# A change to a kernel

A Trainium2 kernel in Tile for eight cores. Each change is traced through the code before it is run; then its result is given, and at the end why.

## The inputs

From the reference program:

~~~python
kernel_name = 'mk_macaron_d1_jaxref_r8_aa2826'
_drawn_inputs = setup_float32
def setup_float32(seed: int=0):
    np.random.seed(seed)
    _w = jnp.asarray
    def _L0_attn_setup():
        import jax, jax.numpy as jnp
        import numpy as np
        from math import sqrt
        ROPE_BASE = 6000.0
        def _rope_tables(seq_len, rope_dim, dtype):
            inv_freq = 1.0 / ROPE_BASE ** (jnp.arange(0, rope_dim, 2, dtype=jnp.float32) / rope_dim)
            t = jnp.arange(seq_len, dtype=jnp.float32)
            freqs = jnp.outer(t, inv_freq)
            emb = jnp.concatenate([freqs, freqs], axis=-1)
            return (jnp.cos(emb).astype(dtype), jnp.sin(emb).astype(dtype))
        def _rotate_half(x):
            x1, x2 = jnp.split(x, 2, axis=-1)
            return jnp.concatenate([-x2, x1], axis=-1)
        key = jax.random.key(0)
        k1, k2, k3 = jax.random.split(key, 3)
        B, S, D = (2, 256, 128)
        H, DK = (16, 64)
        x = jax.random.normal(k1, (B, S, D), dtype=jnp.float32)
        W_qkv = jax.random.normal(k2, (3, H, DK, D), dtype=jnp.float32) * 0.02
        W_o = jax.random.normal(k3, (D, H * DK), dtype=jnp.float32) * 0.02
        return {'x': x, 'W_qkv': W_qkv, 'W_o': W_o}
    _L0_attn_in = _L0_attn_setup()
    def _L0_ffn_setup():
        import jax, jax.numpy as jnp
        import numpy as np
        B, S, D, H, DOUT, E, K = (4, 256, 128, 128, 128, 8, 2)
        key = jax.random.key(0)
        k1, k2, k3, k4 = jax.random.split(key, 4)
        x = jax.random.normal(k1, (B, S, D), dtype=jnp.float32)
        Wr = jax.random.normal(k2, (D, E), dtype=jnp.float32) * 0.02
        Wi = jax.random.normal(k3, (E, D, H), dtype=jnp.float32) * 0.02
        Wo = jax.random.normal(k4, (E, H, DOUT), dtype=jnp.float32) * 0.02
        return {'x': x, 'Wr': Wr, 'Wi': Wi, 'Wo': Wo}
    _L0_ffn_in = _L0_ffn_setup()
    _d = {'L0_attn_x': _L0_attn_in['x'], 'L0_attn_W_qkv': _L0_attn_in['W_qkv'], 'L0_attn_W_o': _L0_attn_in['W_o'], 'L0_ffn_Wr': _L0_ffn_in['Wr'], 'L0_ffn_Wi': _L0_ffn_in['Wi'], 'L0_ffn_Wo': _L0_ffn_in['Wo']}
    _x0 = _d['L0_attn_x']
    _d['L0_attn_x'] = jax.random.normal(jax.random.fold_in(jax.random.key(0), 1), (16, 512, 128), dtype=_x0.dtype)
    del _x0
    return _d
def setup_float32(seed=0):
    import zlib
    import numpy as np
    out = dict(_drawn_inputs(seed))
    spreads = {}
    factors = {'L0_attn_W_qkv': 3.395,
     'L0_attn_W_o': 3.444,
     'L0_ffn_Wr': 5.525,
     'L0_ffn_Wi': 4.832,
     'L0_ffn_Wo': 4.82}
    for name, (base, spread) in spreads.items():
        noise = np.random.default_rng([zlib.crc32(name.encode()), seed]).standard_normal(out[name].shape)
        drawn = base * np.exp(spread * noise) if base else spread * noise
        out[name] = jnp.asarray(drawn.astype(out[name].dtype))
    for name, factor in factors.items():
        out[name] = (out[name] * factor).astype(out[name].dtype)
    return out
def setup_inputs():
    return {k: jnp.asarray(v).astype(jnp.bfloat16) for k, v in setup_float32(0).items()}
~~~

## The kernel

This version passes the check below. Parts that the changes do not touch are left out, as marked.

~~~python
import ml_dtypes
import numpy as np
import concourse.bass as bass
import concourse.tile as tile
from concourse import mybir
BF = mybir.dt.bfloat16
F32 = mybir.dt.float32
ACTF = mybir.ActivationFunctionType
ALU = mybir.AluOpType
AX = mybir.AxisListType
S = 512
D = 128
H = 16
DK = 64
E = 8
B = 2
NU = 4
UT = 256
ROPE_BASE = 6000.0
HP = {'OTq', 'OMq', 'F2q', 'f2qr', 'f2qs', 'OT', 'OM', 'F2h', 'f2s', 'f2rb'}
W = (9,1,1,1,1,8,2,3)
SAFE = 1.0e-25
ENG = mybir.EngineType
KEEP = (1,0,0,0)
KEEPQ = (1,0)
def input_shard_spec():
    return {"L0_attn_x": (("core_a", "core_b", "hbm"), None, None)}
def _rope_table():
# ... lines 29 to 32 left out
    emb = np.concatenate([freqs, freqs], axis=-1)
    cos, sin = np.cos(emb).T, np.sin(emb).T.copy()
    sin[: rope_dim // 2] *= -1.0
    cos4, sin4 = np.tile(cos, (4, 1)), np.tile(sin, (4, 1))
# ... lines 37 to 41 left out
class K:
    def __init__(self, tc, ins, outs):
        self.tc, self.nc, self.ins, self.out = tc, tc.nc, ins, outs[0]
    def run(self):
        tc, nc = self.tc, self.nc
        nc.scalar.preload_act_table_set("natural_log_exp_and_others")
        with (
            tc.sbuf_pool(name="per", bufs=1) as per,
            tc.sbuf_pool(name="wk", bufs=2) as wk,
            tc.tile_pool(name="dr", bufs=1, space=bass.MemoryType.DRAM) as dr,
            tc.psum_pool(name="ps", bufs=2) as ps,
        ):
            self.per, self.wk, self.ps, self.dr = per, wk, ps, dr
            every = per.tile([128, NU, 8, 2 * D], BF, name="every")
            self.every = every
            self.flags = per.tile([128, 8, 1], F32, name="flags")
            with tc.collective(
                replica_groups=[list(range(8))],
                shared_outs=[every[:], self.flags[:]],
                sems=NU + 2,
            ) as cc:
                self.cc = cc
# ... lines 64 to 67 left out
                while n < 40:
                    k = 2 if n < 12 else 1
                    if k == 2:
                        self.Aquad(n // 8, n % 8)
                    elif n < 24:
                        self.Apair(n // 8, n % 8)
                    else:
                        self.Aq(n // 8 - 3, n % 8)
                    for i in range(n, n + k):
                        for f, *a in sched.get(i, []):
                            if f.__name__ in HP:
                                with tc.high_priority():
                                    f(*a)
                            else:
                                f(*a)
                    n += k
                self.flushA()
                self.guard()
                self.OTq(1, 1)
                self.OMq(1)
                self.F2q(1)
                c = self.ctx["F2q", 1]
                self.ffn_router(c)
                self.products(c, 0, big=False, act=4)
                self.ffn_sum(c, 0, 1)
                self.sendq(1)
                for u in range(3):
                    cc.wait_inc(cc.sems[u], 16, acquire=[every[:, u]])
# ... lines 96 to 99 left out
    def store(self):
        nc = self.nc
        for u in range(NU):
            b, hf = u // 2, u % 2
            for t in range(2):
                dst = self.out.rearrange("(r b) (h t p) d -> b h t p r d", b=B, h=2, t=2)[b, hf, t]
                nc.sync.dma_start(out=dst, in_=self.every[:, u, :, t * D : (t + 1) * D])
    def guard(self):
        nc, wk = self.nc, self.wk
        rcs = self.rcs[:].rearrange("p u m a b -> p (u m a b)")
        chk = wk.tile([128, 128], F32, name="chk", bufs=1)
        ok = wk.tile([128, 1], F32, name="ok", bufs=1)
        self.okc = wk.tile([128, 1], F32, name="okc", bufs=1)
        ones = self.per.tile([128, 128], F32, name="ones")
        nc.gpsimd.memset(ones[:], 1.0)
        nc.vector.tensor_scalar(chk[:], rcs, SAFE, None, ALU.is_ge)
        nc.vector.scalar_tensor_tensor(chk[:], rcs, 1.0 / SAFE, chk[:], ALU.is_le, ALU.mult)
        nc.vector.tensor_reduce(ok[:], chk[:], axis=AX.X, op=ALU.min)
        p = self.ps.tile([128, 1], F32, name="ok_p", tag="o", bufs=2)
        nc.tensor.matmul(p[:], ones[:], ok[:], start=True, stop=True)
        nc.vector.tensor_copy(self.okc[:], p[:])
        self.cc.remote_dma_broadcast_einops(
            self.flags[:], self.okc[:], remote_sem=self.cc.sems[NU + 1], repeat="R p f -> S p R f"
        )
        self.cc.wait_inc(self.cc.sems[NU + 1], 16, acquire=[self.flags[:]])
        tot = wk.tile([128, 1], F32, name="tot", bufs=1)
        nc.vector.reduce_sum(tot[:], self.flags[:].rearrange("p r o -> p (r o)"), axis=AX.X)
        self.toti = wk.tile([128, 1], mybir.dt.int32, name="toti", bufs=1)
        nc.vector.tensor_copy(self.toti[:], tot[:])
    def fallback(self):
        nc, tc = self.nc, self.tc
        n_ok = nc.values_load(self.toti[0:1, 0:1], min_val=0, max_val=1024)
        with tc.If(n_ok < 1024):
            for u in range(NU):
                self.LTs(u)
                self.LTx(u)
                for g in range(4):
                    self.QKa(u, g)
                    self.QKn(u, g)
                if u % 2 == 1:
                    for v in (u - 1, u):
                        self.ats[v] = self.wk.tile([128, 2, H, DK], BF, name="at", bufs=3)
# ... lines 142 to 144 left out
                        for k in range(4):
                            self.OT(v, k)
                        self.OM(v)
            with tc.collective(
                replica_groups=[list(range(8))], shared_outs=[self.every[:]], sems=NU
            ) as cc:
                self.cc = cc
                for u in range(NU):
                    self.F2h(u)
                    c = self.ctx["F2", u]
                    self.ffn_router(c)
                    for t in range(2):
                        self.products(c, t, big=False)
                    self.ffn_sum(c, 0, 2)
                    self.send(u)
                for u in range(NU):
                    cc.wait_inc(cc.sems[u], 16, acquire=[self.every[:, u]])
            self.store()
    def attend(self, u, h, qt):
        nc, wk = self.nc, self.wk
# ... lines 165 to 171 left out
                    src[u][j : j + 32, i, 0, qt * 128 : qt * 128 + 128],
                    src[2 * b + kt // 2][j : j + 32, i, 1, (kt % 2) * 128 : (kt % 2) * 128 + 128],
                    start=src is self.rot,
                    stop=src is self.nop,
                    tile_position=(j, 0),
                )
        sf = wk.tile([128, 4, 128], F32, name="sf", tag="yprod1", bufs=4)
        nc.scalar.activation(sf[:, 0:nk], s[:, 0:nk], ACTF.Copy, scale=0.125)
        nc.gpsimd.affine_select(
            sf[:, nk - 1], sf[:, nk - 1], [[-1, 128]], ALU.is_ge, -3.0e38, base=0, channel_multiplier=1
        )
        mx = wk.tile([128, 1], F32, name="fmx", bufs=2)
        nc.vector.tensor_reduce(
            mx[:], sf[:, 0:nk].rearrange("p a b -> p (a b)"), axis=AX.X, op=ALU.max
        )
        nc.vector.tensor_scalar(mx[:], mx[:], -1.0, None, ALU.mult)
        pe = wk.tile([128, 4, 128], BF, name="pe", tag="yprod2", bufs=4)
        nc.scalar.activation(pe[:, 0:nk], sf[:, 0:nk], ACTF.Exp, bias=mx[:])
        tp = self.w_ps([128, 4, 128], BF, name="ft_p")
        for kt in range(nk):
            nc.tensor.transpose(tp[:, kt], pe[:, kt], self.ident[:])
        pT = wk.tile([128, 4, 128], BF, name="pT", tag="yprod2", bufs=4)
        nc.vector.tensor_copy(pT[:, 0:nk], tp[:, 0:nk])
        o = self.ps.tile([128, DK + 1], F32, name="fo_p", tag="o", bufs=2)
        for kt in range(nk):
            nc.tensor.matmul(
                o[:], pT[:, kt], self.V[2 * b + kt // 2][:, kt % 2, h], start=kt == 0, stop=kt == nk - 1
            )
        rc = wk.tile([128, 1], F32, name="frc", bufs=2)
        nc.vector.reciprocal(rc[:], o[:, DK : DK + 1])
        nc.vector.tensor_scalar(self.ats[u][:, qt, h], o[:, 0:DK], rc[:], None, ALU.mult)
    def prologue(self):
        self.ctx = {}
        with self.tc.manual_schedule(engines={ENG.PE, ENG.Activation, ENG.DVE}):
            self.head()
    def head(self):
        nc, wk = self.nc, self.wk
        self.warm(W[0])
        xin = self.x[:].rearrange("p b t d -> p (b t) d")
        xTb = self.per.tile([128, 8, D], BF, name="xTb1")
        g = self.per.tile([128, 8, E], F32, name="g8")
        st = wk.tile([128, 8, 6], F32, name="bnst")
        mv = wk.tile([128, 8, 2], F32, name="bnmv")
        rs = self.per.tile([128, 8], F32, name="rs8")
        c = dict(nt=8, xin=xin, xTb=xTb, g=g, prods={}, xo=[x[:] for x in self.x1])
        self.ctx["F1"] = c
        cb = [None, None]
        def xt(b):
            p = self.w_ps([128, 4, D], BF, name="xT_p")
            for t in range(4 * b, 4 * b + 4):
                nc.tensor.transpose(p[:, t - 4 * b], xin[:, t], self.ident[:])
                nc.vector.bn_stats(st[:, t], xin[:, t])
            nc.scalar.copy(xTb[:, 4 * b : 4 * b + 4], p[:])
            for t in range(4 * b, 4 * b + 4):
                nc.vector.bn_aggr(mv[:, t], st[:, t])
        def logits(b):
            lp = self.ps.tile([128, 4, E], F32, name="lg_p", tag="o", bufs=2)
            for t in range(4 * b, 4 * b + 4):
                nc.tensor.matmul(lp[:, t - 4 * b], xTb[:, t], self.wrh[:], start=True, stop=False)
                nc.tensor.matmul(lp[:, t - 4 * b], xTb[:, t], self.wrl[:], start=False, stop=True)
            r = rs[:, 4 * b : 4 * b + 4]
            nc.scalar.activation(r, mv[:, 4 * b : 4 * b + 4, 1], ACTF.Ln, bias=self.eps[:])
            nc.scalar.activation(r, r, ACTF.Exp, scale=-0.5)
            lg = wk.tile([128, 4, E], F32, name="lg4")
            nc.vector.tensor_copy(lg[:], lp[:])
            cb[b] = dict(nt=4, lg=lg, rs=r, gout=g[:, 4 * b : 4 * b + 4])
        xt(0)
        self.weights_router()
# ... lines 240 to 242 left out
        wiT = self.per.tile([128, E, D], BF, name="wiT")
        for e in range(E):
            nc.tensor.matmul(p[:, e], self.wi[:, e], self.cent[:], start=True, stop=True)
        nc.scalar.copy(wiT[:, 0:4], p[:, 0:4])
        nc.scalar.copy(wiT[:, 4:8], p[:, 4:8])
        self.ffn_router(cb[0])
        xt(1)
        self.warm(W[2])
        self.wall = self.per.tile([128, E, D], BF, name="wall")
        q = self.s_ps([128, E, D], name="wall_p")
        for e in range(E):
            nc.tensor.matmul(q[:, e], wiT[:, e], self.wo[:, e], start=True, stop=True)
        nc.scalar.copy(self.wall[:, 0:4], q[:, 0:4])
        nc.scalar.copy(self.wall[:, 4:8], q[:, 4:8])
        self.warm(W[3])
        wq0 = self.transpose8(self.wq_raw[0], "wq_p")
        self.products(c, 0, big=True)
        self.products(c, 1, big=True, act=4)
        self.weights_qk(0, wq0)
        self.weights_qk(1)
        logits(1)
        self.warm(W[4])
        self.ffn_sum(c, 0, 2)
        self.warm(W[5])
        self.LTs(0)
        self.LTx(0)
        self.warm(W[6])
        self.QKa(0, 0, big=True)
        self.QKn(0, 0)
        self.weights_v()
        self.warm(W[7])
        self.ffn_router(cb[1])
        self.VV(0, 0)
        self.VV(0, 1)
    def schedule(self):
        QKa, QKn, V, relay = self.QKa, self.QKn, self.VV, self.relayout
        OT, OM, LTs, LTx = self.OT, self.OM, self.LTs, self.LTx
        c1 = self.ctx["F1"]
        d = {}
        def at(n, *steps):
            d.setdefault(n, []).extend(steps)
        def qk(u, g):
            QKa(u, g)
            QKn(u, g)
        def f1g(t):
            self.gated(c1, t)
            self.gated(c1, t + 1)
        def f1s1(t):
            self.ffn_sum(c1, t, 2)
        def f1s(t):
            self.ffn_sum2(c1, t, 2)
        def f2rb(u):
            self.ffn_router(self.ctx["F2", u])
        def f2g(u):
            for t in range(2):
                self.products(self.ctx["F2", u], t, big=False, act=4 if u == 0 else 0)
        def f2s(u):
            self.ffn_sum(self.ctx["F2", u], 0, 2)
            self.send(u)
        F2h = self.F2h
        def f1p():
            self.products(c1, 2, big=False)
            self.products(c1, 3, big=False, act=4)
        at(0, (qk, 0, 1), (f1p,), (self.bcast_gates, c1, 4))
        at(1, (qk, 0, 2), (f1s1, 2), (LTs, 1))
        at(2, (LTx, 1), (qk, 0, 3), (relay, 0, 1), (f1g, 4))
        at(3, (qk, 1, 0), (f1s, 4))
        at(4, (V, 1, 0), (qk, 1, 1), (V, 1, 1), (LTs, 2))
        at(5, (qk, 1, 2), (f1g, 6))
        at(6, (qk, 1, 3), (relay, 1, 1), (f1s, 6))
        at(7, (LTx, 2), (LTs, 3), (self.weights_o,))
        at(8, (qk, 2, 0), (LTx, 3))
        at(9, (qk, 2, 1), (relay, 2, 0))
        at(9, (V, 2, 0), (V, 2, 1))
        at(10, (qk, 2, 2))
        at(11, (qk, 2, 3), (relay, 2, 1))
        at(12, (qk, 3, 0), (OT, 0, 0), (OT, 0, 1))
        at(13, (qk, 3, 1), (relay, 3, 0), (V, 3, 0))
        at(14, (qk, 3, 2), (V, 3, 1), (OT, 0, 2), (OT, 0, 3))
        at(15, (qk, 3, 3), (relay, 3, 1), (OM, 0))
        at(16, (F2h, 0))
        at(17, (OT, 1, 0), (OT, 1, 1))
        at(18, (OT, 1, 2), (OT, 1, 3), (f2rb, 0), (OM, 1))
        at(19, (f2g, 0), (F2h, 1))
        at(20, (f2s, 0))
        at(21, (f2rb, 1))
        at(22, (f2g, 1))
        def f2qg(t):
            self.products(self.ctx["F2q", t], 0, big=False)
        def f2qs(t):
            self.ffn_sum(self.ctx["F2q", t], 0, 1)
            self.sendq(t)
        def f2qr(t):
            self.ffn_router(self.ctx["F2q", t])
        at(23, (f2s, 1))
        at(24, (OT, 2, 0), (OT, 2, 1))
        at(25, (OT, 2, 2), (OT, 2, 3), (OM, 2))
        at(26, (F2h, 2))
        at(27, (f2rb, 2))
        at(28, (f2g, 2))
        at(30, (f2s, 2))
        at(32, (self.OTq, 0, 0), (self.OTq, 0, 1), (self.OMq, 0))
        at(33, (self.F2q, 0))
        at(34, (f2qr, 0))
        at(35, (f2qg, 0))
        at(36, (f2qs, 0))
        at(38, (self.OTq, 1, 0))
        return d
    def F2q(self, q):
        nc, wk = self.nc, self.wk
        if q == 0:
            self.res[3] = wk.tile([128, 2, D], BF, name="res")
        xin = self.x2[3][:, q : q + 1]
        p = self.w_ps([128, D], name="xTq_p")
        nc.tensor.transpose(p[:], xin[:, 0], self.identf[:])
        xTb = wk.tile([128, 1, D], BF, name="xTbq")
        xTf = wk.tile([128, D], F32, name="xTfq")
        nc.scalar.copy(xTf[:], p[:])
        nc.vector.tensor_copy(xTb[:, 0], p[:])
        lp = self.w_ps([128, E], name="lgq_p")
        nc.tensor.matmul(lp[:], xTf[:], self.wrf[:], start=True, stop=True)
        mv, rs = self.stats([xin[:, 0]], 1)
        lg = wk.tile([128, 1, E], F32, name="lg1")
        nc.vector.tensor_copy(lg[:, 0], lp[:])
        self.ctx["F2q", q] = dict(
            nt=1, xin=xin, xTb=xTb, lg=lg, prods={}, rs=rs, xo=[self.res[3][:, q : q + 1]]
        )
    def F2h(self, u):
        nc, wk = self.nc, self.wk
        self.res[u] = wk.tile([128, 2, D], BF, name="res")
        xin = self.x2[u][:]
        p = self.w_ps([128, 2, D], name="xTf_p")
        for t in range(2):
            nc.tensor.transpose(p[:, t], xin[:, t], self.identf[:])
        xTb = wk.tile([128, 2, D], BF, name="xTb")
        xTf = wk.tile([128, 2, D], F32, name="xTf")
        nc.scalar.copy(xTf[:], p[:])
        nc.gpsimd.tensor_copy(xTb[:], xTf[:])
        lp = self.w_ps([128, 2, E], name="lg_p")
        for t in range(2):
            nc.tensor.matmul(lp[:, t], xTf[:, t], self.wrf[:], start=True, stop=True)
        mv, rs = self.stats([xin[:, t] for t in range(2)], 2)
        lg = wk.tile([128, 2, E], F32, name="lg2")
        nc.vector.tensor_copy(lg[:], lp[:])
        self.ctx["F2", u] = dict(
            nt=2, xin=xin, xTb=xTb, lg=lg, prods={}, rs=rs, xo=[self.res[u][:]]
        )
    def w_ps(self, shape, dt=F32, name="w"):
        return self.ps.tile(shape, dt, name=name, tag="w", bufs=2)
    def s_ps(self, shape, dt=F32, name="sb"):
        return self.ps.tile(shape, dt, name=name, tag="s", bufs=2)
    def loads(self):
        nc, per, ins = self.nc, self.per, self.ins
        self.x = per.tile([128, B, 4, D], BF, name="x")
        xin = ins["L0_attn_x"].rearrange("b (t p) d -> p b t d", p=128)
        nc.sync.dma_start(out=self.x[:, 0], in_=xin[:, 0])
        self.wr = per.tile([128, E], BF, name="wr")
        nc.sync.dma_start(out=self.wr[:], in_=ins["L0_ffn_Wr"][:, :])
        nc.sync.dma_start(out=self.x[:, 1], in_=xin[:, 1])
        self.wi = per.tile([128, E, D], BF, name="wi")
        nc.scalar.dma_start(out=self.wi[:], in_=ins["L0_ffn_Wi"].rearrange("e d h -> d e h"))
        self.wo = per.tile([128, E, D], BF, name="wo")
        nc.scalar.dma_start(out=self.wo[:], in_=ins["L0_ffn_Wo"].rearrange("e h d -> h e d"))
        self.wq_raw = [self.wk.tile([128, 8, D], BF, name="wq_raw", tag="xg", bufs=4) for _ in range(3)]
# ... lines 407 to 410 left out
        self.tab = per.tile([128, 2, 2, UT], BF, name="tab")
        nc.sync.dma_start(out=self.tab[:].rearrange("p a b c -> p (a b c)"), in_=tab[:, :])
        nc.sync.dma_start(out=self.wq_raw[2][:], in_=wq[:, 2])
        self.wout_raw = per.tile([128, 8, D], BF, name="wout_raw")
# ... lines 415 to 417 left out
        self.identf = per.tile([128, 128], F32, name="identf")
        nc.gpsimd.memset(self.identf[:], 1.0)
        nc.gpsimd.affine_select(
            self.identf[:], self.identf[:], [[1, 128]], ALU.is_equal, 0.0, base=0, channel_multiplier=-1
        )
        self.zero = per.tile([128, 512], BF, name="zero")
        nc.vector.memset(self.zero[:], 0.0)
        self.wm = self.ps.tile([128, 512], F32, name="warm_p", tag="o", bufs=2)
        self.ident = per.tile([128, 128], BF, name="ident")
        nc.vector.tensor_copy(self.ident[:], self.identf[:])
        self.cent = per.tile([128, 128], BF, name="cent")
        nc.vector.tensor_scalar(self.cent[:], self.identf[:], 1.0 / 128.0, None, ALU.subtract)
        self.x1 = [per.tile([128, 2, D], F32, name=f"x1_{u}") for u in range(NU)]
        self.x2 = [per.tile([128, 2, D], F32, name=f"x2_{u}") for u in range(NU)]
        self.rcs = per.tile([128, NU, 8, 2, 2], F32, name="rcs")
        self.eps = per.tile([128, 1], F32, name="eps")
        nc.vector.memset(self.eps[:], 1e-5)
        self.rep = per.tile([128, 8, 8], F32, name="rep")
        nc.gpsimd.memset(self.rep[:], 3.0e38)
        self.rot, self.nop = {}, {}
        self.F = [per.tile([128, 8, 2, UT], BF, name=f"F{u}") for u in range(NU)]
        self.Z = [
            [self.dr.tile([2, 128, 2, 2 * UT], BF, name=f"Z{u}_{k}") for k in range(2)]
            for u in range(NU)
        ]
        self.V = [per.tile([128, 2, H, DK + 1], BF, name=f"V{u}") for u in range(NU)]
        for u in range(NU):
            nc.gpsimd.memset(self.V[u][:, :, :, DK : DK + 1], 1.0)
        self.xT, self.xh, self.ats, self.aT, self.res, self.pend = {}, {}, {}, {}, {}, []
    def warm(self, n):
        for _ in range(n):
            self.nc.tensor.matmul(
                self.wm[:], self.zero[:, 0:128], self.zero[:], start=True, stop=True
            )
    def transpose8(self, src3, name):
        p = self.w_ps([128, 8, 128], BF, name=name)
        for i in range(8):
            self.nc.tensor.transpose(p[:, i], src3[:, i], self.ident[:])
        return p
    def weights_router(self):
        nc, per = self.nc, self.per
        p = self.w_ps([128, E], name="wr_p")
        nc.tensor.matmul(p[:], self.cent[:], self.wr[:], start=True, stop=True)
        self.wrf = per.tile([128, E], F32, name="wrf")
        nc.vector.tensor_copy(self.wrf[:], p[:])
        self.wrh = per.tile([128, E], BF, name="wrh")
        nc.vector.tensor_copy(self.wrh[:], self.wrf[:])
        self.wrl = per.tile([128, E], BF, name="wrl")
        nc.vector.tensor_tensor(self.wrl[:], self.wrf[:], self.wrh[:], ALU.subtract)
    def weights_qk(self, q, p=None):
        nc, per = self.nc, self.per
# ... lines 469 to 472 left out
        w = per.tile([128, 2, H * 32], BF, name=f"wQ{q}")
        pv = p[:].rearrange("d j (h z l) -> d z j h l", z=2, l=4)
        for z in range(2):
            nc.scalar.copy(w[:, z].rearrange("d (h l j) -> d j h l", j=8, l=4), pv[:, z])
        wP = per.tile([128, H, 2, 16], BF, name=f"wP{q}")
        wv = w[:, 0].rearrange("d (h z k) -> d h z k", h=H, z=2)
        for z in range(2):
            nc.gpsimd.tensor_copy(wP[:, :, z], wv[:, :, 1 - z])
        self.wQ.append(w)
        self.wP.append(wP)
    def weights_v(self):
        p = self.transpose8(self.wq_raw[2], "wv_p")
        self.wV = self.per.tile([128, H * DK], BF, name="wV")
        self.nc.scalar.copy(self.wV[:].rearrange("d (p j) -> d j p", j=8), p[:])
    def weights_o(self):
        p = self.transpose8(self.wout_raw, "wout_p")
        self.wOT = self.per.tile([128, 8, D], BF, name="wOT")
        self.nc.scalar.copy(self.wOT[:], p[:])
    def stats(self, xt, nt):
        nc, wk = self.nc, self.wk
        st = wk.tile([128, 8, 6], F32, name="bnst")
        mv = wk.tile([128, 8, 2], F32, name="bnmv")
        rs = wk.tile([128, 8], F32, name="rs", bufs=4)
        for t in range(nt):
            nc.vector.bn_stats(st[:, t], xt[t])
        for t in range(nt):
            nc.vector.bn_aggr(mv[:, t], st[:, t])
        nc.scalar.activation(rs[:, 0:nt], mv[:, 0:nt, 1], ACTF.Ln, bias=self.eps[:])
        nc.scalar.activation(rs[:, 0:nt], rs[:, 0:nt], ACTF.Exp, scale=-0.5)
        return mv, rs
    def ffn_router(self, c):
        nc, wk = self.nc, self.wk
        nt, lg, rs = c["nt"], c["lg"], c["rs"]
        mx = wk.tile([128, nt, 8], F32, name=f"mx{nt}")
        for t in range(nt):
            nc.vector.max(mx[:, t], lg[:, t])
        ex = wk.tile([128, nt, E], F32, name=f"ex{nt}")
        nc.vector.tensor_tensor(
            ex[:], lg[:], mx[:, :, 0:1].to_broadcast([128, nt, E]), ALU.subtract
        )
        nc.vector.tensor_tensor(
            ex[:], ex[:], rs[:, 0:nt].unsqueeze(2).to_broadcast([128, nt, E]), ALU.mult
        )
        nc.scalar.activation(ex[:], ex[:], ACTF.Exp)
        nc.vector.tensor_copy(self.rep[:, 0:nt, 0:2], mx[:, :, 0:2])
        lr = wk.tile([128, nt, E], F32, name=f"lr{nt}")
        for t in range(nt):
            nc.vector.match_replace(lr[:, t], self.rep[:, t], lg[:, t], -3.0e38)
        g = c.get("gout")
        if g is None:
            c["g"] = g = wk.tile([128, nt, E], F32, name=f"g{nt}")[:]
        nc.vector.tensor_tensor(g, lg[:], lr[:], ALU.not_equal)
        nc.vector.tensor_tensor(g, g, ex[:], ALU.mult)
        sm = wk.tile([128, nt], F32, name=f"sm{nt}")
        nc.vector.reduce_sum(sm[:], ex[:], axis=AX.X)
        nc.vector.reciprocal(sm[:], sm[:])
        nc.vector.scalar_tensor_tensor(sm[:], sm[:], 0.5, rs[:, 0:nt], ALU.mult, ALU.mult)
        nc.vector.tensor_tensor(
            g, g, sm[:].unsqueeze(2).to_broadcast([128, nt, E]), ALU.mult
        )
    def products(self, c, t, big, act=0):
        nc, wk = self.nc, self.wk
        g, xTb = c["g"], c["xTb"]
        nq = 1 if big else 2
        ne = E // nq
        outp = []
        for q in range(nq):
            y = self.s_ps([128, E, D], name="yb_p") if big else self.w_ps([128, 4, D], name="y_p")
            for z in range(ne // 4):
                e0 = q * 4 + z * 4
                nc.tensor.matmul(
                    y[:, z * 4 : z * 4 + 4].rearrange("p e d -> p (e d)"),
                    xTb[:, t],
                    self.wall[:, e0 : e0 + 4].rearrange("p e d -> p (e d)"),
                    start=True,
                    stop=True,
                )
            pr = wk.tile([128, ne, D], BF, name="yprod%d" % nq, tag="yprod%d" % nq, bufs=4)
            na = ne if (nq == 2 and q == 1 and act) else (act if nq == 1 else 0)
            for e in range(ne - na, ne):
                nc.scalar.activation(
                    pr[:, e], y[:, e], ACTF.Copy, scale=g[:, t, q * ne + e : q * ne + e + 1]
                )
            if na < ne:
                nc.vector.tensor_tensor(
                    pr[:, 0 : ne - na],
                    y[:, 0 : ne - na],
                    g[:, t, q * ne : q * ne + ne - na].unsqueeze(2).to_broadcast([128, ne - na, D]),
                    ALU.mult,
                )
            outp += [pr[:, e] for e in range(ne)]
        c["prods"][t] = outp
    def ffn_out(self, c, t0, n, o):
        xo = c["xo"][t0 // 2]
        self.nc.vector.tensor_tensor(xo[:, 0:n], c["xin"][:, t0 : t0 + n], o[:], ALU.add)
    def ffn_sum(self, c, t0, n):
        nc = self.nc
        o = self.w_ps([128, n, D], name="ffo_p")
        for t in range(n):
            for e in range(E):
                nc.tensor.matmul(
                    o[:, t], self.ident[:], c["prods"][t0 + t][e], start=e == 0, stop=e == E - 1
                )
        self.ffn_out(c, t0, n, o)
    def bcast_gates(self, c, t0=0):
        nc, wk = self.nc, self.wk
        nt = c["nt"]
        p = self.w_ps([nt * E, 128], name="gT_p")
        nc.tensor.transpose(p[:], c["g"][:].rearrange("p t e -> p (t e)"), self.identf[:])
        gT = wk.tile([nt * E, 128], BF, name=f"gT{nt}")
        nc.scalar.copy(gT[:], p[:])
        gd = self.dr.tile([nt * E, 128], BF, name="gd%d" % self.nc.next_id())
        nc.sync.dma_start(out=gd[:], in_=gT[:])
        c["gb"] = {}
        for t in range(t0, nt, 2):
            gb = wk.tile([128, 2 * E, 128], BF, name="gb")
# ... lines 589 to 597 left out
    def gated(self, c, t):
        nc, wk = self.nc, self.wk
        xg = wk.tile([128, E, 128], BF, name="xg", tag="xg", bufs=4)
        nc.vector.tensor_tensor(
            xg[:],
            c["xTb"][:, t].unsqueeze(1).to_broadcast([128, E, 128]),
            c["gb"][t],
            ALU.mult,
        )
        c["prods"][t] = xg
    def ffn_sum2(self, c, t0, n):
        nc = self.nc
        o = self.w_ps([128, n, D], name="ffo_p")
        for t in range(n):
            for e in range(E):
                nc.tensor.matmul(
                    o[:, t], c["prods"][t0 + t][:, e], self.wall[:, e], start=e == 0, stop=e == E - 1
                )
        self.ffn_out(c, t0, n, o)
    def LTs(self, u):
        nc, wk = self.nc, self.wk
        xt = [self.x1[u][:, t] for t in range(2)]
        mv, rs = self.stats(xt, 2)
        xh = wk.tile([128, 2, D], BF, name="xhb")
        for t in range(2):
            eng = nc.vector
            eng.tensor_scalar(
                xh[:, t], xt[t], mv[:, t, 0:1], rs[:, t : t + 1], ALU.subtract, ALU.mult
            )
        self.xh[u] = xh
    def LTx(self, u):
        nc, wk = self.nc, self.wk
        xh = self.xh[u]
        p = self.w_ps([128, UT], BF, name="xbT_p")
        for t in range(2):
            nc.tensor.transpose(p[:, t * 128 : t * 128 + 128], xh[:, t], self.ident[:])
        self.xT[u] = wk.tile([128, UT], BF, name="xbT")
        nc.scalar.copy(self.xT[u][:], p[:])
    def QKa(self, u, i, big=False):
        nc, wk = self.nc, self.wk
        xT = self.xT[u]
        if i == 0:
            self.rot[u] = wk.tile([128, 4, 2, UT], BF, name="rot", bufs=3)
            self.nop[u] = wk.tile([128, 4, 2, UT], BF, name="nop", bufs=3)
        pr = wk.tile([128, 2, 2, UT], BF, name="qkprod", bufs=3)
        if big:
            rb = self.s_ps([128, 2, 2, UT], name="qrb_p")
        for q in range(2):
# ... lines 646 to 662 left out
    def QKn(self, u, i):
        n = self.w_ps([128, 2, UT], name="qn_p")
        for q in range(2):
            self.nc.tensor.matmul(
                n[:, q], self.wQ[q][:, 1, i * 128 : i * 128 + 128], self.xT[u][:], start=True, stop=True
            )
        self.nc.scalar.copy(self.nop[u][:, i], n[:])
    def relayout(self, u, k):
        nc = self.nc
        z = self.Z[u][k]
        for rn, src in enumerate((self.rot[u], self.nop[u])):
            nc.sync.dma_start(
                out=z[:, :, rn].rearrange("g w c -> w g c"),
                in_=src[:, 2 * k : 2 * k + 2].rearrange("w g q c -> w g (q c)"),
            )
        nc.sync.dma_start(
            out=self.F[u][:, 4 * k : 4 * k + 4].rearrange("w m q c -> w m (q c)"),
            in_=z[:].rearrange("g (j w) r c -> (w r) (g j) c", j=2),
        )
    def VV(self, u, t):
        nc = self.nc
        for q in range(2):
            v = self.w_ps([128, 8, DK], name="v_p")
            nc.tensor.matmul(
                v[:].rearrange("p a b -> p (a b)"),
                self.xT[u][:, t * 128 : t * 128 + 128],
                self.wV[:, q * 512 : q * 512 + 512],
                start=True,
                stop=True,
            )
            nc.scalar.copy(self.V[u][:, t, q * 8 : q * 8 + 8, 0:DK], v[:])
    def blocks(self, u):
        b, hf = u // 2, u % 2
        if u not in self.ats:
            self.ats[u] = self.wk.tile([128, 2, H, DK], BF, name="at", bufs=3)
        out = []
        if hf == 1:
            out.append([(2 * b, 0, 0, 256, 0), (2 * b, 1, 0, 256, 256)])
        out.append([(u, 0, 0, 256, 0), (u, 1, 128, 128, 256)])
        return out
    def expS(self, s, blk):
        w = blk[-1][3] + blk[-1][4]
        pt = self.wk.tile([128, 2, 512], BF, name="pt", bufs=6)
        self.nc.scalar.activation(pt[:, :, 0:w], s[:, :, 0:w], ACTF.Exp, scale=0.125)
        return pt
    def mask(self, pt):
        dg = pt[:].rearrange("p a (c k) -> p a c k", c=2)[:, :, :, 0:128]
        self.nc.gpsimd.affine_select(
            dg, dg, [[0, 2], [0, 2], [1, 128]], ALU.is_ge, 0.0, base=0, channel_multiplier=-1
        )
# ... lines 713 to 737 left out
    def Aq(self, qt, m):
# ... lines 739 to 753 left out
        pt = self.wk.tile([128, 2, 512], BF, name="pt", bufs=6)
# ... lines 755 to 761 left out
    def flushq(self, m, pt, qt):
        nc, nk = self.nc, 3 + qt
        ob = self.ps.tile([128, 512], F32, name="o_p", tag="o", bufs=2)
# ... lines 765 to 802 left out
    def flushA(self):
        for p in self.pend:
            if len(p) == 4:
                self.flushq(*p[1:])
            else:
                self.flush1(*p)
        self.pend = []
    def flush1(self, u, m, pts):
        nc, wk, ps = self.nc, self.wk, self.ps
        b, hf = u // 2, u % 2
        ob = ps.tile([128, 512], F32, name="o_p", tag="o", bufs=2)
        o = ob[:, 0 : 4 * (DK + 1)].rearrange("p (a b c) -> p a b c", a=2, b=2)
        for _ in range(KEEP[u]):
            nc.tensor.matmul(ob[:], self.zero[:, 0:128], pts[0][:, :, 0:256], start=True, stop=True)
        for qt in range(2):
            for a in range(2):
# ... lines 819 to 837 left out
    def OT(self, u, g):
        nc = self.nc
        at = self.ats[u]
        if g == 0:
            self.aT[u] = self.wk.tile([128, 8, UT], BF, name="aT")
        p = self.w_ps([128, 2, UT], BF, name="aT_p")
        for c in range(2):
            m = g * 2 + c
# ... lines 846 to 851 left out
        if u == 3 and g > 0:
            nc.scalar.copy(self.aT[u][:, g * 2 : g * 2 + 2], p[:])
        else:
            nc.vector.tensor_copy(self.aT[u][:, g * 2 : g * 2 + 2], p[:])
    def OTq(self, t, g):
        nc = self.nc
        at = self.ats[3]
        if t == 0 and g == 0:
            self.aT[3] = self.wk.tile([128, 8, UT], BF, name="aT")
        p = self.w_ps([128, 4, 128], BF, name="aT_p")
        for c in range(4):
            m = g * 4 + c
            nc.tensor.transpose(
                p[:, c], at[:, t, 2 * m : 2 * m + 2].rearrange("p a k -> p (a k)"), self.ident[:]
            )
        nc.vector.tensor_copy(self.aT[3][:, g * 4 : g * 4 + 4, t * 128 : t * 128 + 128], p[:])
    def OMq(self, t):
        nc, aT = self.nc, self.aT[3]
        o = self.w_ps([128, D], name="wo_p")
        for c in range(8):
            nc.tensor.matmul(
                o[:], aT[:, c, t * 128 : t * 128 + 128], self.wOT[:, c], start=c == 0, stop=c == 7
            )
        nc.vector.tensor_tensor(self.x2[3][:, t], self.x1[3][:, t], o[:], ALU.add)
    def OM(self, u):
        nc, aT = self.nc, self.aT[u]
        o = self.w_ps([128, 2, D], name="wo_p")
        for t in range(2):
            for c in range(8):
                nc.tensor.matmul(
                    o[:, t], aT[:, c, t * 128 : t * 128 + 128], self.wOT[:, c], start=c == 0, stop=c == 7
                )
        nc.vector.tensor_tensor(self.x2[u][:], self.x1[u][:], o[:], ALU.add)
    def sendq(self, t):
        self.cc.remote_dma_broadcast_einops(
            self.every[:, 3, :, t * D : (t + 1) * D],
            self.res[3][:, t],
            remote_sem=self.cc.sems[3 + t],
            repeat="R p f -> S p R f",
        )
    def send(self, u):
        self.cc.remote_dma_broadcast_einops(
            self.every[:, u],
            self.res[u][:].rearrange("p t d -> p (t d)"),
            remote_sem=self.cc.sems[u],
            repeat="R p f -> S p R f",
        )
def kernel(tc: tile.TileContext, ins: dict, outs: list) -> None:
    K(tc, ins, outs).run()
~~~

## The check

Each version is built for the chip and then run in the instruction-level simulator with its race detector on. The run must end, and the outputs must be finite and agree with the reference within bounds. A version can fail by a data race, a semaphore race, a deadlock, NaN or inf, wrong values, a read of memory that it has not written, or a refusal by the build. The simulator fills memory that was never written with NaN and refuses most reads of bytes that still belong to an earlier tile. Tile gives a tile its slot at its first write; tiles of one tag take their slots in the order in which the code first writes them, while other ready work may be reordered; a deadlock over slots is found when the kernel is built. The race detector takes semaphore waits and drains, with what follows from them, as order. Queue order serves between TensorE's matmuls and transposes, except in the row-tile case below; on another engine it does not order a compute instruction's write after an earlier compute instruction's read, whatever the distance. It also counts as data races, when nothing orders them, two engines on one PSUM bank and 32-partition quadrant, reads included; two matmuls from different row tiles of one tiling mode into one bank and quadrant; and two Pool instructions in which different Q7 cores both read or both write the same 16 partitions, the cores being counted from each operand's start partition. A wait on an engine's compute instruction covers its earlier compute instructions. Most reads of SBUF or PSUM bytes last written under another tensor's name are refused, padding included.

## Change 1, to the kernel above

~~~diff
--- before.py
+++ after.py
@@ -17,7 +17,7 @@
 NU = 4
 UT = 256
 ROPE_BASE = 6000.0
-HP = {'OTq', 'OMq', 'F2q', 'f2qr', 'f2qs', 'OT', 'OM', 'F2h', 'f2s', 'f2rb'}
+HP = {'OT', 'OMq', 'OTq', 'LTs', 'LTx', 'OM'}
 W = (9,1,1,1,1,8,2,3)
 SAFE = 1.0e-25
 ENG = mybir.EngineType
@@ -85,8 +85,8 @@
                 self.guard()
                 self.OTq(1, 1)
                 self.OMq(1)
-                self.F2q(1)
-                c = self.ctx["F2q", 1]
+                self.F2h(7, 1)
+                c = self.ctx["F2", 7]
                 self.ffn_router(c)
                 self.products(c, 0, big=False, act=4)
                 self.ffn_sum(c, 0, 1)
@@ -150,8 +150,8 @@
             ) as cc:
                 self.cc = cc
                 for u in range(NU):
-                    self.F2h(u)
-                    c = self.ctx["F2", u]
+                    self.F2h(2 * u, 2)
+                    c = self.ctx["F2", 2 * u]
                     self.ffn_router(c)
                     for t in range(2):
                         self.products(c, t, big=False)
@@ -175,7 +175,7 @@
                     stop=src is self.nop,
                     tile_position=(j, 0),
                 )
-        sf = wk.tile([128, 4, 128], F32, name="sf", tag="yprod1", bufs=4)
+        sf = wk.tile([128, 4, 128], F32, name="sf", tag="yprod1", bufs=2)
         nc.scalar.activation(sf[:, 0:nk], s[:, 0:nk], ACTF.Copy, scale=0.125)
         nc.gpsimd.affine_select(
             sf[:, nk - 1], sf[:, nk - 1], [[-1, 128]], ALU.is_ge, -3.0e38, base=0, channel_multiplier=1
@@ -185,12 +185,12 @@
             mx[:], sf[:, 0:nk].rearrange("p a b -> p (a b)"), axis=AX.X, op=ALU.max
         )
         nc.vector.tensor_scalar(mx[:], mx[:], -1.0, None, ALU.mult)
-        pe = wk.tile([128, 4, 128], BF, name="pe", tag="yprod2", bufs=4)
+        pe = wk.tile([128, 4, 128], BF, name="pe", tag="yprod2", bufs=8)
         nc.scalar.activation(pe[:, 0:nk], sf[:, 0:nk], ACTF.Exp, bias=mx[:])
         tp = self.w_ps([128, 4, 128], BF, name="ft_p")
         for kt in range(nk):
             nc.tensor.transpose(tp[:, kt], pe[:, kt], self.ident[:])
-        pT = wk.tile([128, 4, 128], BF, name="pT", tag="yprod2", bufs=4)
+        pT = wk.tile([128, 4, 128], BF, name="pT", tag="yprod2", bufs=8)
         nc.vector.tensor_copy(pT[:, 0:nk], tp[:, 0:nk])
         o = self.ps.tile([128, DK + 1], F32, name="fo_p", tag="o", bufs=2)
         for kt in range(nk):
@@ -291,14 +291,13 @@
             self.ffn_sum(c1, t, 2)
         def f1s(t):
             self.ffn_sum2(c1, t, 2)
-        def f2rb(u):
-            self.ffn_router(self.ctx["F2", u])
-        def f2g(u):
-            for t in range(2):
-                self.products(self.ctx["F2", u], t, big=False, act=4 if u == 0 else 0)
-        def f2s(u):
-            self.ffn_sum(self.ctx["F2", u], 0, 2)
-            self.send(u)
+        def f2r(t0):
+            self.ffn_router(self.ctx["F2", t0])
+        def f2p(t0, t, act=0):
+            self.products(self.ctx["F2", t0], t, big=False, act=act)
+        def f2s(t0, t, n=2):
+            self.ffn_sum(self.ctx["F2", t0], t, n)
+        send, sendq = self.send, self.sendq
         F2h = self.F2h
         def f1p():
             self.products(c1, 2, big=False)
@@ -320,73 +319,45 @@
         at(13, (qk, 3, 1), (relay, 3, 0), (V, 3, 0))
         at(14, (qk, 3, 2), (V, 3, 1), (OT, 0, 2), (OT, 0, 3))
         at(15, (qk, 3, 3), (relay, 3, 1), (OM, 0))
-        at(16, (F2h, 0))
         at(17, (OT, 1, 0), (OT, 1, 1))
-        at(18, (OT, 1, 2), (OT, 1, 3), (f2rb, 0), (OM, 1))
-        at(19, (f2g, 0), (F2h, 1))
-        at(20, (f2s, 0))
-        at(21, (f2rb, 1))
-        at(22, (f2g, 1))
-        def f2qg(t):
-            self.products(self.ctx["F2q", t], 0, big=False)
-        def f2qs(t):
-            self.ffn_sum(self.ctx["F2q", t], 0, 1)
-            self.sendq(t)
-        def f2qr(t):
-            self.ffn_router(self.ctx["F2q", t])
-        at(23, (f2s, 1))
-        at(24, (OT, 2, 0), (OT, 2, 1))
-        at(25, (OT, 2, 2), (OT, 2, 3), (OM, 2))
-        at(26, (F2h, 2))
-        at(27, (f2rb, 2))
-        at(28, (f2g, 2))
-        at(30, (f2s, 2))
+        at(18, (OT, 1, 2), (OT, 1, 3), (OM, 1))
+        at(19, (F2h, 0, 4))
+        at(20, (f2r, 0))
+        at(21, (f2p, 0, 0, 4))
+        at(22, (f2p, 0, 1, 4))
+        at(23, (f2s, 0, 0), (f2p, 0, 2, 4))
+        at(24, (send, 0), (OT, 2, 0), (OT, 2, 1))
+        at(25, (OT, 2, 2), (OT, 2, 3), (f2p, 0, 3, 4))
+        at(26, (OM, 2))
+        at(27, (f2s, 0, 2), (send, 1))
         at(32, (self.OTq, 0, 0), (self.OTq, 0, 1), (self.OMq, 0))
-        at(33, (self.F2q, 0))
-        at(34, (f2qr, 0))
-        at(35, (f2qg, 0))
-        at(36, (f2qs, 0))
-        at(38, (self.OTq, 1, 0))
+        at(33, (F2h, 4, 3))
+        at(34, (f2r, 4))
+        at(35, (f2p, 4, 0))
+        at(36, (f2p, 4, 1), (f2p, 4, 2))
+        at(37, (f2s, 4, 0), (send, 2))
+        at(38, (f2s, 4, 2, 1), (sendq, 0), (self.OTq, 1, 0))
         return d
-    def F2q(self, q):
-        nc, wk = self.nc, self.wk
-        if q == 0:
-            self.res[3] = wk.tile([128, 2, D], BF, name="res")
-        xin = self.x2[3][:, q : q + 1]
-        p = self.w_ps([128, D], name="xTq_p")
-        nc.tensor.transpose(p[:], xin[:, 0], self.identf[:])
-        xTb = wk.tile([128, 1, D], BF, name="xTbq")
-        xTf = wk.tile([128, D], F32, name="xTfq")
-        nc.scalar.copy(xTf[:], p[:])
-        nc.vector.tensor_copy(xTb[:, 0], p[:])
-        lp = self.w_ps([128, E], name="lgq_p")
-        nc.tensor.matmul(lp[:], xTf[:], self.wrf[:], start=True, stop=True)
-        mv, rs = self.stats([xin[:, 0]], 1)
-        lg = wk.tile([128, 1, E], F32, name="lg1")
-        nc.vector.tensor_copy(lg[:, 0], lp[:])
-        self.ctx["F2q", q] = dict(
-            nt=1, xin=xin, xTb=xTb, lg=lg, prods={}, rs=rs, xo=[self.res[3][:, q : q + 1]]
-        )
-    def F2h(self, u):
-        nc, wk = self.nc, self.wk
-        self.res[u] = wk.tile([128, 2, D], BF, name="res")
-        xin = self.x2[u][:]
-        p = self.w_ps([128, 2, D], name="xTf_p")
-        for t in range(2):
+    def F2h(self, t0, nt):
+        nc, wk = self.nc, self.wk
+        xin = self.x2a[:, t0 : t0 + nt]
+        p = self.w_ps([128, nt, D], name="xTf_p")
+        for t in range(nt):
             nc.tensor.transpose(p[:, t], xin[:, t], self.identf[:])
-        xTb = wk.tile([128, 2, D], BF, name="xTb")
-        xTf = wk.tile([128, 2, D], F32, name="xTf")
-        nc.scalar.copy(xTf[:], p[:])
-        nc.gpsimd.tensor_copy(xTb[:], xTf[:])
-        lp = self.w_ps([128, 2, E], name="lg_p")
-        for t in range(2):
+        xTb = wk.tile([128, 4, D], BF, name="xTb")
+        xTf = wk.tile([128, 4, D], F32, name="xTf")
+        nc.scalar.copy(xTf[:, 0:nt], p[:])
+        if nt == 1:
+            nc.vector.tensor_copy(xTb[:, 0:nt], p[:])
+        else:
+            nc.gpsimd.tensor_copy(xTb[:, 0:nt], xTf[:, 0:nt])
+        lp = self.w_ps([128, nt, E], name="lg_p")
+        for t in range(nt):
             nc.tensor.matmul(lp[:, t], xTf[:, t], self.wrf[:], start=True, stop=True)
-        mv, rs = self.stats([xin[:, t] for t in range(2)], 2)
-        lg = wk.tile([128, 2, E], F32, name="lg2")
+        mv, rs = self.stats([xin[:, t] for t in range(nt)], nt)
+        lg = wk.tile([128, nt, E], F32, name=f"lg{nt}")
         nc.vector.tensor_copy(lg[:], lp[:])
-        self.ctx["F2", u] = dict(
-            nt=2, xin=xin, xTb=xTb, lg=lg, prods={}, rs=rs, xo=[self.res[u][:]]
-        )
+        self.ctx["F2", t0] = dict(nt=nt, xin=xin, xTb=xTb, lg=lg, prods={}, rs=rs, t0=t0)
     def w_ps(self, shape, dt=F32, name="w"):
         return self.ps.tile(shape, dt, name=name, tag="w", bufs=2)
     def s_ps(self, shape, dt=F32, name="sb"):
@@ -428,7 +399,9 @@
         self.cent = per.tile([128, 128], BF, name="cent")
         nc.vector.tensor_scalar(self.cent[:], self.identf[:], 1.0 / 128.0, None, ALU.subtract)
         self.x1 = [per.tile([128, 2, D], F32, name=f"x1_{u}") for u in range(NU)]
-        self.x2 = [per.tile([128, 2, D], F32, name=f"x2_{u}") for u in range(NU)]
+        self.x2a = per.tile([128, 2 * NU, D], F32, name="x2a")
+        self.x2 = [self.x2a[:, 2 * u : 2 * u + 2] for u in range(NU)]
+        self.resa = per.tile([128, 2 * NU, D], BF, name="resa")
         self.rcs = per.tile([128, NU, 8, 2, 2], F32, name="rcs")
         self.eps = per.tile([128, 1], F32, name="eps")
         nc.vector.memset(self.eps[:], 1e-5)
@@ -547,7 +520,7 @@
                     start=True,
                     stop=True,
                 )
-            pr = wk.tile([128, ne, D], BF, name="yprod%d" % nq, tag="yprod%d" % nq, bufs=4)
+            pr = wk.tile([128, ne, D], BF, name="yprod%d" % nq, tag="yprod%d" % nq, bufs=2 if nq == 1 else 8)
             na = ne if (nq == 2 and q == 1 and act) else (act if nq == 1 else 0)
             for e in range(ne - na, ne):
                 nc.scalar.activation(
@@ -563,8 +536,11 @@
             outp += [pr[:, e] for e in range(ne)]
         c["prods"][t] = outp
     def ffn_out(self, c, t0, n, o):
-        xo = c["xo"][t0 // 2]
-        self.nc.vector.tensor_tensor(xo[:, 0:n], c["xin"][:, t0 : t0 + n], o[:], ALU.add)
+        if "xo" in c:
+            dst = c["xo"][t0 // 2][:, 0:n]
+        else:
+            dst = self.resa[:, c["t0"] + t0 : c["t0"] + t0 + n]
+        self.nc.vector.tensor_tensor(dst, c["xin"][:, t0 : t0 + n], o[:], ALU.add)
     def ffn_sum(self, c, t0, n):
         nc = self.nc
         o = self.w_ps([128, n, D], name="ffo_p")
@@ -881,18 +857,18 @@
                 nc.tensor.matmul(
                     o[:, t], aT[:, c, t * 128 : t * 128 + 128], self.wOT[:, c], start=c == 0, stop=c == 7
                 )
-        nc.vector.tensor_tensor(self.x2[u][:], self.x1[u][:], o[:], ALU.add)
+        nc.vector.tensor_tensor(self.x2[u], self.x1[u][:], o[:], ALU.add)
     def sendq(self, t):
         self.cc.remote_dma_broadcast_einops(
             self.every[:, 3, :, t * D : (t + 1) * D],
-            self.res[3][:, t],
+            self.resa[:, 6 + t],
             remote_sem=self.cc.sems[3 + t],
             repeat="R p f -> S p R f",
         )
     def send(self, u):
         self.cc.remote_dma_broadcast_einops(
             self.every[:, u],
-            self.res[u][:].rearrange("p t d -> p (t d)"),
+            self.resa[:, 2 * u : 2 * u + 2].rearrange("p t d -> p (t d)"),
             remote_sem=self.cc.sems[u],
             repeat="R p f -> S p R f",
         )
~~~

### Trace

1. The hunks, in order.
 - `HP` now holds OT, OMq, OTq, LTs, LTx, OM. This touches priorities only.
 - Tail: `F2h(7, 1)` and `ctx["F2", 7]` replace `F2q(1)`.
 - Fallback: `F2h(2 * u, 2)` and key `2 * u`.
 - `attend`: tag yprod1 goes from 4 to 2 slots, yprod2 from 4 to 8.
 - Schedule: new helpers f2r, f2p, f2s. Row tiles 0-3 go as one context, 4-6 as a second, 7 as a third. Sends move to 24, 27, 37, 38.
 - `F2q` is removed. `F2h(t0, nt)` uses w-tag PSUM, xTb and xTf of four tiles, and `lg{nt}`.
 - `loads`: `x2a` and `resa` in `per`; `x2` becomes a list of views.
 - `products`: slot counts match the hunk above.
 - `ffn_out`: destination is `xo` if present, else `resa`.
 - `OM`, `sendq`, `send`: operands move to the views and to `resa`.

2. Priorities. Could a raised LTs or LTx starve a slot? `LTx` takes one "w" slot, and first writes of a tag follow code order, so LTx cannot overtake an older "w" tile. In code order each "w" tile is filled and read by its own helper, so the oldest always drains. `f.__name__` exists on the bound methods `send` and `sendq` as well as on the local functions. Priority moves only ready work.

3. Who writes `x2a` before each F2h reads it?
 - `F2h(0, 4)` at 19 reads columns 0-3. `OM(0)` at 15 writes `self.x2[0]` = 0:2, and `OM(1)` at 18 writes 2:4.
 - `F2h(4, 3)` at 33 reads 4, 5, 6. `OM(2)` at 26 writes 4:6, and `OMq(0)` at 32 writes `self.x2[3][:, 0]`, which is column 6.
 - `F2h(7, 1)` follows `OMq(1)`, which writes column 7.
 Each read trails its write in code, under the one name x2a, so Tile draws the dependency. `OMq` still indexes `self.x2[3][:, t]`, legal on a view; `OM` dropped its `[:]`.

4. F2h shapes and PSUM. `p = self.w_ps([128, nt, D])` at nt=4 is 4*128*4 = 2048 bytes, exactly one bank; at nt=3 it is 1536. The "w" slot already held `[128, 8, 128]` BF, also 2048. The transposes write 512 bytes each, inside the bank. `lp` is at most 128 bytes. Each `lp[:, t]` group is a single start/stop matmul, so a later start, which by the Trainium skill's PSUM page clears has_written bits but no data, harms nothing.
 For nt=1, ScalarE and VectorE both read `p`. Does that collide on a bank? Tile serialises two engines on one bank of a tensor, so the reads are ordered. For larger nt, GpSimd copies xTf to xTb, both SBUF, so it never touches PSUM. `xTf[:, 0:nt]` and `xTb[:, 0:nt]` are written before exactly columns t < nt are read; nothing unwritten is consumed.

5. Router at nt 4, 3, 1, 2. `lg4`, `mx4`, `ex4`, `lr4`, `sm4` share tags with head's four-tile contexts of identical shape. Those finish in `head`, so the two slots are free by 19. `g4` is new because `gout` is absent. The nt=3 names are all new. `rep[:, 0:nt, 0:2]` fits the eight rows of `rep`. `rs` comes from `stats` with `[128, 8]`, sliced to nt; LTs, its other printed user, is last scheduled at 7, so four rs slots cannot be exhausted between 19 and 20.

6. Slots of yprod2 by hand. Each small `products` call takes two.
 - At 0: f1p takes 4; f1s1 at 1 frees them.
 - At 21 and 22: tiles 0 and 1 take 4. At 23 `f2s(0, 0)` consumes them before `f2p(0, 2, 4)` takes 2, then 25 takes 2, and 27 consumes them.
 - At 35 and 36: three calls take 6; 37 consumes four and 38 two.
 - Tail: `products(c, 0, ...)` takes 2.
 The code-order maximum is 6 of 8. No wait circle arises.

7. yprod1 with 2 slots. Head calls `products(c, 0, big=True)` and `products(c, 1, big=True, act=4)`: one tile each, then `ffn_sum(c, 0, 2)` reads both. Does a third big call come before that sum on a manually scheduled engine? The later printed calls all have `big=False`, and head's missing lines 240 to 242 stand before wiT and wall exist. Two slots hold. In the fallback, each `sf` (2048 bytes, as yprod1) is done after its own Exp. pe and pT declare 8 and sf declares 2, matching `products`.

8. Act paths. `f2p(0, t, 4)` gives na = ne = 4 at q=1, so all four experts go through ScalarE and the DVE branch is skipped; at q=0 na=0 and DVE does all four. `pr` is fully written either way. Scale operands `g[:, t, 4+e : 5+e]` are [128,1].

9. Sums and sends. `ffn_out` for c1 keeps `xo`, so x1 is still its target. For contexts without it:
 - `f2s(0, 0)` writes resa 0:2, and send(0) at 24 reads 0:2.
 - `f2s(0, 2)` writes 2:4, and send(1) reads 2:4.
 - `f2s(4, 0)` writes 4:6, and send(2) reads 4:6.
 - `f2s(4, 2, 1)` writes column 6, and sendq(0) reads `resa[:, 6]`.
 - the tail with t0=7, n=1 writes column 7, and sendq(1) reads it.
 `c["xin"][:, t0 : t0 + n]` indexes within the context, e.g. xin[:, 2:3] of 4..6 is column 6: correct.
 One persistent tile now serves several in-flight sends. Does a DVE write collide with a send's read? The column ranges are disjoint in the main pass, and any tracked overlap only adds a wait.

10. Semaphores. send(0), send(1), send(2) use sems 0-2, the sendqs use 3 and 4, the guard 5. Each is still incremented once per sender; only the issue point moved. The printed waits cover 0-2; lines 96 to 99 are left out and unchanged. All cores issue in the same order.

11. Fallback. `F2h(2 * u, 2)` sets t0 = 2u; `ffn_sum(c, 0, 2)` writes resa 2u:2u+2, and `send(u)` reads the same, u=3 included (6:8). These rewrite columns that the first pass sent: Tile orders the overwrite after the recorded send read of the same tile. lg2 and g2 names remain available through `f"lg{nt}"` and `f"g{nt}"`.

12. Space per partition. yprod1 -4096, yprod2 +4096, resa +2048, res -1024, xTb +1024, xTf +2048, xTbq and xTfq -1536, nt=3 and g4 tiles near +1300. Growth is about 3.9 KB. A rough sum of the printed tiles (F 32768, V 16640, every 16384, rot and nop 24576, at and pt 12288 each, and so on) comes to about 195 KB against roughly 213 KB, leaving well over 5 KiB.

13. Weighing. No fault was found. The riskiest new access is `send` reading `resa` while later FFN sums write the same tile. It closes on `dst = self.resa[:, c["t0"] + t0 : c["t0"] + t0 + n]`, whose ranges equal the sent ranges and are written earlier in code. Next is the cut of yprod1 to two slots, closed by head's two big calls before its sum. The forecast is a pass, with residual risk in lines left out that might use the old slot counts or `self.res`.

Verdict before the run: it passes the check (chance of passing: 86 in 100).

### Result

The version passed the check.

## Why change 1 passed

A near version deadlocked:

~~~text
concourse.bass_interp.DeadlockException: Deadlock detected!
Tile yprod2_2093 (needed by I-2094, InstTensorTensor from kernel.py::530) is waiting for a slot of tag 'yprod2' (without tag= or offset=, a tile's tag is its name) of pool 'wk' (bufs=4); all of that tag's slots are held by yprod2_2054, yprod2_2058, yprod2_2085, yprod2_2089.
Tile ffo_p_2122 (needed by I-2123, InstMatmult from kernel.py::549) is waiting for a slot of tag 'w' of pool 'ps' (bufs=2); all of that tag's slots are held by y_p_2091, y_p_2095.
If the tiles on a line above must be live at the same time, raise bufs= for their tag or give some of them another tag.
[cut]
~~~

From that version to this one:

~~~diff
--- before.py
+++ after.py
@@ -18,5 +18,5 @@
 UT = 256
 ROPE_BASE = 6000.0
-HP = {'LTx', 'OT', 'OTq', 'LTs', 'OMq', 'OM'}
+HP = {'OT', 'OMq', 'OTq', 'LTs', 'LTx', 'OM'}
 W = (9,1,1,1,1,8,2,3)
 SAFE = 1.0e-25
@@ -176,5 +176,5 @@
                     tile_position=(j, 0),
                 )
-        sf = wk.tile([128, 4, 128], F32, name="sf", tag="yprod1", bufs=4)
+        sf = wk.tile([128, 4, 128], F32, name="sf", tag="yprod1", bufs=2)
         nc.scalar.activation(sf[:, 0:nk], s[:, 0:nk], ACTF.Copy, scale=0.125)
         nc.gpsimd.affine_select(
@@ -186,10 +186,10 @@
         )
         nc.vector.tensor_scalar(mx[:], mx[:], -1.0, None, ALU.mult)
-        pe = wk.tile([128, 4, 128], BF, name="pe", tag="yprod2", bufs=4)
+        pe = wk.tile([128, 4, 128], BF, name="pe", tag="yprod2", bufs=8)
         nc.scalar.activation(pe[:, 0:nk], sf[:, 0:nk], ACTF.Exp, bias=mx[:])
         tp = self.w_ps([128, 4, 128], BF, name="ft_p")
         for kt in range(nk):
             nc.tensor.transpose(tp[:, kt], pe[:, kt], self.ident[:])
-        pT = wk.tile([128, 4, 128], BF, name="pT", tag="yprod2", bufs=4)
+        pT = wk.tile([128, 4, 128], BF, name="pT", tag="yprod2", bufs=8)
         nc.vector.tensor_copy(pT[:, 0:nk], tp[:, 0:nk])
         o = self.ps.tile([128, DK + 1], F32, name="fo_p", tag="o", bufs=2)
@@ -521,5 +521,5 @@
                     stop=True,
                 )
-            pr = wk.tile([128, ne, D], BF, name="yprod%d" % nq, tag="yprod%d" % nq, bufs=4)
+            pr = wk.tile([128, ne, D], BF, name="yprod%d" % nq, tag="yprod%d" % nq, bufs=2 if nq == 1 else 8)
             na = ne if (nq == 2 and q == 1 and act) else (act if nq == 1 else 0)
             for e in range(ne - na, ne):
~~~

The tightest place is the tag `yprod2` around trips 35 to 37. Each `products` call with `big=False` writes two tiles of it, and only `ffn_sum` frees them. The change queues `(f2p, 4, 0)`, `(f2p, 4, 1)` and `(f2p, 4, 2)` before `(f2s, 4, 0)`, so six tiles are live. The line `bufs=2 if nq == 1 else 8` gives eight slots, with `pe` and `pT` declaring the same 8.

The near version had 4 there. Its message shows the circle: `yprod2_2093` waits while `yprod2_2054`, `yprod2_2058`, `yprod2_2085` and `yprod2_2089` hold all four slots, which fits the first two calls. Their release needs `ffo_p_2122`, which waits for tag `w`, held by `y_p_2091` and `y_p_2095`, likely the third call's two products. The first of those is released only by the write into `yprod2_2093`.

In the kernel before the change, `f2g` made two calls, four tiles, and `f2s` summed them before the next group, so four slots were enough. The first context here also peaks at four, because `(f2s, 0, 0)` stands before `(f2p, 0, 2, 4)`.

The rule comes from the check and the message: first writes of one tag follow code order, and a slot frees only after its tile's last access, here the last read.

On a chip. No chip run of this version is shown, and a pass in the simulator leaves that open.

The trace in hindsight. The forecast was right. Step 6 decided it: its recount of 6 live tiles against 8 slots is exactly the margin the near run lacked.

Step 2 is false in "each "w" tile is filled and read by its own helper": `wq0` is filled by `transpose8` and read in `weights_qk`. Its "so the oldest always drains" also fails as a general claim, since in the near run two `y_p` tiles hold `w` forever.

Step 10 is false in "incremented once per sender": each sender adds 2, 16 in all.

Step 12's growth recounts to about 3.9 KB, but its total is false. The printed tiles alone sum to about 212 KB, near 106 in `per` and 106 in `wk`, so the claimed "well over 5 KiB" below 213 KB is not there. That the build took the version shows that it fits, but narrowly. The pass settles the closing doubt about left-out uses of `self.res` or old slot counts.

To carry over. When a schedule groups more producer calls before the sum that frees their tiles, count the live tiles of that tag against its `bufs`, and check whether the sum's own PSUM tile shares a tag with the stalled producers' inputs.
